# A change to a kernel

A Trainium2 kernel in raw Bass. Each change is traced through the code before it is run; then its result is given, and at the end why.

## The inputs

From the reference program:

~~~python
kernel_name = 'mk_gps_d1_gnn_r8_34b063'
~~~

The reference program's inputs, by name, type and shape:

~~~text
x: float32 [6250, 256]
src: int32 [206250]
dst: int32 [206250]
L0_gnn_W: float32 [256, 256]
L0_gnn_b: float32 [256]
L0_mix_w_qkv: float32 [1536, 256]
L0_mix_w_out: float32 [256, 512]
L0_mix_b_out: float32 [256]
L0_ffn_gate_w: float32 [256, 8]
L0_ffn_gate_b: float32 [8]
L0_ffn_w1: float32 [8, 256, 1024]
L0_ffn_b1: float32 [8, 1024]
L0_ffn_w2: float32 [8, 1024, 256]
L0_ffn_b2: float32 [8, 256]
~~~

## The kernel

This version passes the check below. Parts that the changes do not touch are left out, as marked.

~~~python
import concourse.bass as bass
import numpy as np
from concourse import mybir
from contextlib import ExitStack
# ... lines 5 to 10 stand in the diff
AX = mybir.AxisListType
P = 128
N = 6250
D = 256
DC = D // P
E = 206250
NB = -(-N // P)
NPAD = NB * P
LAST = N - (NB - 1) * P
EP = -(-E // P)
TAIL = E - (P - 1) * EP
HT = 16
NBE = NB + NB % 2
LOW = 64
HIGH = NPAD // LOW
HS = -(-EP // HT)
NT = HS * HT
HBUF = 4
HFIRST = 11
HLEAD = 2
# ... lines 31 to 43 left out
XMAX = E // SLOT + 1
H = 8
DH = 64
INNER = H * DH
IC = INNER // P
NE = 8
FF = 1024
FC = FF // P
# ... lines 52 to 54 left out
CLAST = CAP - (CT - 1) * P
CEVEN = -(-CAP // 2) * 2
HSCALE = 2048.0
TOKW = 2 * D
# ... lines 59 to 67 stand in the diff
G_PAIR, G_FIRST = 5, 3
EB = 7
assert NB % EB == 0
KSTEP = 256.0
# ... lines 72 to 80 left out
def build(nc, x, src, dst, gnn_w, gnn_b, w_qkv, w_out, b_out, gate_w, gate_b, w1, b1, w2, b2, out):
    ctx = ExitStack()
    def sb(name, shape, dt=F32):
        return ctx.enter_context(nc.sbuf_tensor(name, shape, dt))
    def sem(name):
        return ctx.enter_context(nc.semaphore(name))
# ... lines 87 to 92 left out
    def room(stack, name, shape, dt=F32):
        return stack.enter_context(nc.sbuf_tensor(name, shape, dt, side="right"))
    reg_a = room(early, "reg_a", [P, NB * D])
    reg_c = room(early, "reg_c", [P, 8800])
    reg_e = room(early, "reg_e", [P, 4416])
# ... lines 98 to 100 left out
    w1_hi, w1_lo = (room(ctx, f"w1_{n}", [P, DC, FF], F32R) for n in ("hi", "lo"))
    w2_hi, w2_lo = (room(ctx, f"w2_{n}", [P, FC, D], F32R) for n in ("hi", "lo"))
    xT_hi, xT_lo = (room(ctx, f"xT_{n}", [P, DC, CROWS], F32R) for n in ("hi", "lo"))
    y_fine, y_nan = (room(ctx, f"y_{n}", [P, D], I32) for n in ("fine", "nan"))
    reg_b = sb("reg_b", [P, NB * D])
    reg_d = sb("reg_d", [P, 3328])
    xn_all = reg_a[:, 0:NB * D].rearrange("p (t d) -> p t d", t=NB)
# ... lines 108 to 115 left out
    WN = DC * FF
    h_all = reg_b[:, :].bitcast(F16).rearrange("p (t d) -> p t d", t=NB)
    w1_raw = reg_b[:, 0:WN].rearrange("p (c f) -> p c f", c=DC)
    w2_raw = reg_b[:, WN:2 * WN].rearrange("p (f d) -> p f d", f=FC)
    GXN = CT * TOKW
# ... lines 121 to 130 stand in the diff
    head_lo = head_oh[:, 0:P * 16].rearrange("p (t v) -> p t v", t=16)
    head_eq, head_lt = (head_oh[:, (P + k * NBE) * 16:(P + (k + 1) * NBE) * 16].rearrange("p (t v) -> p t v", t=16)
                        for k in range(2))
    src_raw = reg_c[:, 0:NT].bitcast(I32)
# ... lines 135 to 137 left out
    assert 2 * NT <= HBUF * (LOW + HIGH) * HT // 2
    oh_lo, oh_hi = [], []
    for _ in range(HBUF):
# ... lines 141 to 171 left out
    wkv_nat = reg_e[:, 0:2048].rearrange("p (c d) -> p c d", c=8)
    wkv_f = reg_e[:, 0:2048].rearrange("p (c e) -> p c e", c=DC)
    wout_nat = reg_e[:, 2048:3072].rearrange("p (c d) -> p c d", c=DC)
    b1_nat = reg_e[0:NE * FC, 3072:3200]
    kv_mean = reg_e[:, 3200:3232]
    sq = reg_e[:, 0:2048].rearrange("p (m d) -> p m d", m=2)
    k_sb = reg_e[:, 2048:3072].rearrange("p (m d) -> p m d", m=2)
    v_sb = reg_e[:, 3072:4096].rearrange("p (m d) -> p m d", m=2)
    r_sb = reg_e[:, 0:1024].rearrange("p (c d) -> p c d", c=IC)
    bd_sb = reg_e[:, 2048:2560].rearrange("p (c d) -> p c d", c=IC)
# ... lines 182 to 188 stand in the diff
    tiny = reg_e[:, 4096:4416]
    iota_v = sb("iota_v", [P, P], F16)
    iota_h = sb("iota_h", [P, 2 * NB], F16)
    iota_k = sb("iota_k", [P, SLOT])
    ident = sb("ident", [P, P])
# ... lines 194 to 200 stand in the diff
    iota_64 = sb("iota_64", [P, NE * CT])
    rev_8 = sb("rev_8", [P, NE])
    node_0 = sb("node_0", [P, NB])
    node_1 = sb("node_1", [P, NB])
# ... lines 205 to 213 left out
    more_at = sb("more_at", [1, 64], I32)
# ... lines 215 to 218 left out
    deg = sb("deg", [P, NB])
    deg_sd = sb("deg_sd", [P, NB])
    deg_rs = sb("deg_rs", [P, NB])
    wkv_hl = reg_w[:, 0:2048].bitcast(F16).rearrange("p (l c e) -> p l c e", l=2, c=DC)
    wq, woutT = (reg_w[:, k:k + 1024].rearrange("p (c d) -> p c d", c=IC) for k in (2048, 3072))
    mix_hl = sb("mix_hl", [P, 2, DC, D], F16)
    norm_bc, gnn_b_bc = sb("norm_bc", [P, D]), sb("gnn_b_bc", [P, D])
    mix_bc, b_out_bc = sb("mix_bc", [P, D]), sb("b_out_bc", [P, D])
    gate_w_sb = sb("gate_w_sb", [P, DC, NE])
# ... lines 228 to 234 left out
    gw_hl = x_t[:, :, :].rearrange("p m d -> p (m d)").bitcast(F16).rearrange("p (l c d) -> p l c d", l=2, c=DC)
    hist_sb = sb("hist_sb", [LOW, HIGH])
# ... lines 237 to 245 left out
    def small(n=1):
        a = next(names)
        for _ in range(n - 1):
# ... lines 249 to 252 left out
    f_ss, f_nr, f_nc, f_rn, f_sd2, f_rstd = (small(2) for _ in range(6))
    f_bn = [small(6) for _ in range(2)]
    f_mv = small(4).rearrange("p (m s) -> p m s", s=2)
    r_log, r_diff, r_eq, r_exp, r_cum = (small(2 * NE).rearrange("p (m e) -> p m e", m=2) for _ in range(5))
    r_hot = small(NE).bitcast(F16).rearrange("p (m e) -> p m e", m=2)
    r_top, r_first, r_sum, r_prb, r_pos, r_drop, r_base, r_place, r_low, r_high = (small(2) for _ in range(10))
    r_slot, r_low_i, r_high_i = (small(2).bitcast(I32) for _ in range(3))
# ... lines 260 to 262 left out
    bank = [ctx.enter_context(nc.psum_tensor(f"bank{k}", [P, 512], F32)) for k in range(8)]
    kv_ps = (bank[1:3], bank[5:7])
    dots_ps = bank[3]
    kvT_ps = bank[4]
    hw_ps = bank[0][:, 0:D]
    hist_ps = bank[7][0:LOW, 0:HIGH]
    deg_ps = bank[7][:, 128:128 + NB]
    head_ps, end_ps = bank[0][:, 0:NB], bank[7][:, 192:192 + NB]
    degT_ps, more_ps = bank[7][0:NB, 256:384], bank[7][0:1, 384:384 + NB]
# ... lines 272 to 278 stand in the diff
    mix_ps = bank[7][:, :].rearrange("p (m d) -> p m d", m=2)
    r_ps, m_ps, mix_n2 = (bank[1], bank[7]), bank[7], bank[7][:, 0:D]
    gate_ps = bank[7][:, 0:2 * NE].rearrange("p (m e) -> p m e", m=2)
    total_ps = bank[7][:, 0:NE]
    cum_ps = bank[4][:, 384:384 + 2 * NE].rearrange("p (m e) -> p m e", m=2)
# ... lines 284 to 288 left out
    edge_set, end_ready, degin_set, degT_ready, more_set, more_ready, more_out = (
        sem(n) for n in ("edge_set", "end_ready", "degin_set", "degT_ready", "more_set", "more_ready", "more_out"))
    slots_in, key_int, key_mask = sem("slots_in"), sem("key_int"), sem("key_mask")
    in_rt, rin_set = sem("in_rt"), sem("rin_set")
    hi_set, hi16_set, hist_out, deg_ready = sem("hi_set"), sem("hi16_set"), sem("hist_out"), sem("deg_ready")
    wT_ready, wT_out = sem("wT_ready"), sem("wT_out")
    hot_ready, hot_used, hist_done = sem("hot_ready"), sem("hot_used"), sem("hist_done")
    deg_set, deg_rt, deg_ok = sem("deg_set"), sem("deg_rt"), sem("deg_ok")
    ln_act, ln_var, ln_rec, ln_bias, xn_set = (sem(n) for n in ("ln_act", "ln_var", "ln_rec", "ln_bias", "xn_set"))
    edge_pool = sem("edge_pool")
    h_hi, h_lo, h_pool = sem("h_hi"), sem("h_lo"), sem("h_pool")
    dve_pre, b_in, gw_in = sem("dve_pre"), sem("b_in"), sem("gw_in")
    xnT_set, hw_ready, hw_out = sem("xnT_set"), sem("hw_ready"), sem("hw_out")
    passed, base_set, kv_v = sem("passed"), sem("base_set"), sem("kv_v")
    key_set, key_ready, key_out, tiles_set, tile_ready, tile_out = (
        sem(n) for n in ("key_set", "key_ready", "key_out", "tiles_set", "tile_ready", "tile_out"))
# ... lines 305 to 309 left out
    kv_ready, kv_sq, k_out, kv_dve, kv_root, v_out, dots_done = (
        sem(n) for n in ("kv_ready", "kv_sq", "k_out", "kv_dve", "kv_root", "v_out", "dots_done"))
    bd_zero = sem("bd_zero")
    wkv_prep, mix_prep = sem("wkv_prep"), sem("mix_prep")
    WKV = {n: i + 1 for i, n in enumerate((
        "mean_set", "sq_set", "n2_ready", "norm_set", "norm_rt", "unit_set", "unit_hi", "wkv_set"))}
    MIX = {n: i + 1 for i, n in enumerate((
        "bd_set", "r_ready", "r_out", "m_ready", "m_out", "mix_sq_set", "mix_n2_ready", "mix_max", "mix_rt", "mix_unit",
# ... lines 318 to 338 left out
    def main_phase(eng, gnn, prepare, first, second, tail):
        for b in range(3):
            gnn(b, b % 2, lambda place: prepare(b, place))
        def pair(q):
            gnn(q * 2 + 3, 1, lambda place: first(q, place))
            gnn(q * 2 + 4, 0, lambda place: second(q, place))
        pair(0)
        with eng.Fori(1, NQ - 2) as q:
# ... lines 347 to 358 stand in the diff
        return isinstance(q, int) and q == 0
    def fixed(b, n):
        return isinstance(b, int) and b == n
    def blocks_of(q):
        return 1 if isinstance(q, int) and q == NQ else 2
    def apart(eng):
        eng.sem_inc(passed, 1)
    def more_rounds(eng, b, work):
        first = eng.value_load(more_at[0:1, ds(b, 1)], min_val=0, max_val=XMAX)
        last = eng.value_load(more_at[0:1, ds(b + 1, 1)], min_val=0, max_val=XMAX)
        with eng.If(first < last):
            with eng.Fori(first, last) as r:
                work(r)
    def sum_part(s):
# ... lines 373 to 381 stand in the diff
        with eng.Fori(1, NE // 2 - 1) as i:
            for k in range(2):
                expert(i * 2 + k, k, True)
        expert(NE - 2, 0, True)
        expert(NE - 1, 1, False)
    def filled(e, eng):
        return eng.value_load(tokens[0:1, ds(e, 1)], min_val=0, max_val=N)
    def if_filled(eng, count, g, work, signals, also=None):
# ... lines 390 to 392 left out
        with eng.If(count > GROUPS[g][0] * P):
            work()
        with eng.Else():
            for signal, before, n in signals:
                eng.wait_ge(signal, before)
                eng.sem_inc(signal, n)
            if also:
                also()
    def columns(g):
        t0, n = GROUPS[g]
        return slice(t0 * P, min((t0 + n) * P, CEVEN))
# ... lines 404 to 410 left out
    def _(sp):
# ... lines 412 to 419 left out
        sp.dma_start(wkv_nat, wv[:, IC:3 * IC, :]).then_inc(wkv_in, 16)
        sp.dma_start(gw_f, gnn_w.rearrange("(c p) d -> p c d", p=P)).then_inc(gw_in, 16)
        for g, (t, n) in enumerate(XG):
# ... lines 423 to 425 left out
            sp.dma_start(xn_all[:, t:t + n, :],
                         x[t * P:(t + n) * P, :].rearrange("(t p) d -> p t d", p=P)).then_inc(x_in[g], 16)
        sp.dma_start(xn_all[0:LAST, NB - 1, :], x[(NB - 1) * P:N, :]).then_inc(x_in[3], 16)
# ... lines 429 to 432 left out
        sp.dma_start(wq[:, :, :], wv[:, 0:IC, :]).then_inc(w_in2, 16)
        sp.dma_start(gate_w_sb[:, :, :], gate_w.rearrange("(c p) d -> p c d", p=P)).then_inc(w_in2, 16)
        sp.dma_start(gnn_b_bc[:, :], gnn_b.rearrange("(a d) -> a d", a=1).to_broadcast([P, D])).then_inc(b_in, 16)
        sp.dma_start(b_out_bc[:, :], b_out.rearrange("(a d) -> a d", a=1).to_broadcast([P, D])).then_inc(b_in, 16)
        sp.dma_start(gate_b_bc[:, :], gate_b.rearrange("(a d) -> a d", a=1).to_broadcast([P, NE])).then_inc(b_in, 16)
        def pair_rows(rows, q):
            first, n = q * (2 * P), 2 * P
            if blocks_of(q) == 1:
                n = LAST if rows is x or rows is out else P
            rows = rows[ds(first, n), :]
# ... lines 443 to 495 left out
    def _(pool):
        g = nc.gpsimd
        g.memset(src_raw[:, TAIL:NT], NPAD - 1).then_inc(pads_set, 1)
        g.memset(xn_all[:, NB - 1, :], 0.0).then_inc(pads_set, 1)
# ... lines 500 to 534 left out
        g.memset(ones[:, :], 1.0).then_inc(consts, 1)
# ... lines 536 to 548 left out
        def pace():
            q, i = divmod(n_paced[0], G_PAIR)
            if i == 0:
                pool.wait_ge(hot_used, HBUF + HFIRST - 1 + HBUF * q)
# ... lines 553 to 555 left out
        def rows_of(b0):
            for b in range(b0, b0 + EB):
                if b0:
                    pace()
                g.indirect_dma_start(out=dst_rows[:, b, :].bitcast(I32), out_offset=None, in_=dst_table,
                                     in_offset=bass.IndirectOffsetOnAxis(ap=row_i[:, b:b + 1], axis=0)
                                     ).then_inc(rows_in[b0 // EB % 2], 16)
        def starts_of(b0):
            at = slice(b0, b0 + EB)
            pool.wait_ge(rows_in[b0 // EB % 2], 16 * EB * (b0 // EB // 2 + 1))
# ... lines 566 to 569 left out
            while n > 1:
                half = n - n // 2
# ... lines 572 to 575 left out
            g.tensor_copy(edge_i[:, at], edge_0[:, at]).then_inc(edge_set, 1)
        def slots_of(b0):
            pool.wait_ge(edge_set, b0 // EB + 1)
# ... lines 579 to 611 left out
        def block_keys(b, k):
            pool.wait_ge(key_int, b + 1)
            apart(pool)
            g.tensor_copy(key_deg[:, :], deg_k[:, ds(b, 1)])
            g.tensor_copy(key_t[k][:, :, :], key_i).then_inc(key_mask, 1)
            pool.wait_ge(key_mask, b * 2 + 1)
            apart(pool)
            g.tensor_scalar(key_off[:, :], iota_k[:, :], key_deg[:, :], 0.0, ALU.subtract, ALU.max).then_inc(key_mask, 1)
            pool.wait_ge(key_mask, b * 2 + 2)
            apart(pool)
            g.tensor_tensor(key_t[k][:, 0, :], key_t[k][:, 0, :], key_off, ALU.add).then_inc(key_set, 1)
        def h_part(tiles):
            for t in tiles:
# ... lines 625 to 627 left out
                g.tensor_tensor(h_all[:, t, D:2 * D], left, h_all[:, t, 0:D], ALU.subtract).then_inc(h_pool, 1)
                if t > H_POOL[0]:
                    pool.wait_ge(h_pool, t - H_POOL[0])
        pool.wait_ge(degin_set, 3)
        block_keys(0, 0)
        pool.wait_ge(deg_ok, 1)
        pool.wait_ge(hw_out, H_POOL[-1] + 1)
# ... lines 635 to 637 left out
        pool.wait_ge(end_ready, 1)
        pool.wait_ge(more_out, 1)
# ... lines 640 to 647 left out
        def first(q):
# ... lines 649 to 667 left out
        pool.wait_ge(b_in, 48)
# ... lines 669 to 735 left out
    def _(act):
        a = nc.scalar
        act.sem_inc(tile_out, len(tile_ps))
# ... lines 739 to 742 left out
        a.activation(hi16, hi_i.unsqueeze(2).to_broadcast([P, NT, 2]), ACT.Copy).then_inc(hi16_set, 1)
        def weights_out(n):
            act.wait_ge(wT_ready, max(n + 1, 4))
            ps = wT_ps[n]
            if n < 4:
                ins = a.activation(wkv_f[:, :, 2 * n * P:(2 * n + 2) * P].rearrange("p c (m e) -> p m c e", m=2),
                                   ps[:, :].rearrange("p (m c e) -> p m c e", m=2, c=DC), ACT.Copy)
            elif n < 6:
                ins = a.activation(woutT[:, :, (n - 4) * P:(n - 3) * P], ps[:, :].rearrange("p (c d) -> p c d", c=IC),
                                   ACT.Copy)
            else:
                ins = a.activation(b1_cols[:, :], ps[:, 0:NE * FC], ACT.Copy)
            ins.then_inc(wT_out, 1)
        def node_rows(t):
            return xn_all[:, ds(t, 1), :].rearrange("p a d -> p (a d)")
        def ln_means(q):
            for m in range(blocks_of(q)):
                ins = a.activation(ln_junk[m], node_rows(q * 2 + m), ACT.Copy, scale=-1.0 / D, accum_out=ln_nm[:, m:m + 1])
            ins.then_inc(ln_act, 1)
        def ln_vars(q):
# ... lines 763 to 770 left out
            a.activation(ln_sd[:, 0:w], ln_sq[:, 0:w], ACT.Sqrt, bias=eps[:, :], scale=1.0 / D).then_inc(ln_var, 1)
        def ln_rows(q):
            act.wait_ge(ln_bias, q + 1)
            if not fixed(q, 0):
                act.wait_ge(kvT_ready, q)
            apart(act)
            for m in range(blocks_of(q)):
                ins = a.activation(xn_t[:, m, :], node_rows(q * 2 + m), ACT.Identity, bias=ln_nb[:, m:m + 1],
                                   scale=ln_rs[:, m:m + 1])
            ins.then_inc(xn_set, 1)
        def high_T(q):
# ... lines 782 to 784 left out
            a.activation(xnT_t[:, 0, 0:w, :], kvT_ps[:, 0:w * D].rearrange("p (m d) -> p m d", m=w), ACT.Copy,
                         scale=HSCALE).then_inc(kvT_out, 1)
        def kv_squares(q, m):
            act.wait_ge(kv_ready, q * 4 + 2 * m + 1)
            a.activation(sq[:, m, 0:INNER], kv_ps[m][0][:, :], ACT.Square, scale=HSCALE ** -2)
            act.wait_ge(kv_ready, q * 4 + 2 * m + 2)
            a.activation(sq[:, m, INNER:2 * INNER], kv_ps[m][1][:, :], ACT.Square, scale=HSCALE ** -2
                         ).then_inc(kv_sq, 1)
            a.activation(k_sb[:, m, :], kv_ps[m][0][:, :], ACT.Copy, scale=HSCALE ** -2).then_inc(k_out, 1)
            act.wait_ge(hw_ready, q * 2 + m + 1)
            apart(act)
            a.activation(node_rows(q * 2 + m), hw_ps, ACT.Copy).then_inc(hw_out, 1)
        def kv_roots(q, m):
            act.wait_ge(kv_dve, q * 2 + m + 1)
            at = slice(m * 2 * H, (m + 1) * 2 * H)
            a.activation(kv_sd[:, at], kv_var[:, at], ACT.Sqrt, scale=1.0 / DH).then_inc(kv_root, 1)
# ... lines 801 to 804 left out
        def key_evac(b, k):
            act.wait_ge(key_ready, b + 1)
            a.activation(kT[k], twice(key_ps), ACT.Copy).then_inc(key_out, 1)
        def kv_pair(q):
            nxt, stat = after(q, 1), after(q, 2)
            kv_squares(q, 0)
            if nxt is not None:
                ln_rows(nxt)
# ... lines 813 to 823 stand in the diff
        def roots():
            act.wait_ge(deg_set, 1)
# ... lines 826 to 838 stand in the diff
                weights_out(n)
            act.wait_ge(x_in[0], 16)
            ln_means(0)
            ln_vars(0)
            act.wait_ge(gw_in, 16)
            act.wait_ge(wkv_prep, WKV["mean_set"])
            a.activation(wkv_sq, wkv_f, ACT.Square)
            a.activation(gw_sq, gw_f, ACT.Square).then_inc(wkv_prep, 1)
# ... lines 847 to 853 left out
            for n in range(4, 7):
                weights_out(n)
            act.wait_ge(wkv_prep, WKV["unit_set"])
            a.activation(wkv_hl[:, 0], wkv_f, ACT.Copy, scale=HSCALE)
# ... lines 858 to 868 stand in the diff
        def half_out(b, k):
            act.wait_ge(agg_out, b + 1)
            act.wait_ge(agg_done, b + 1)
            apart(act)
            a.activation(agg_lo[:, k, :], agg_ps[k][:, D:2 * D], ACT.Copy, scale=rin[:, ds(b, 1)]).then_inc(agg_half, 1)
        def more(b, k):
            def work(r):
                act.wait_ge(x_keyT, r + 1)
                apart(act)
                a.activation(x_kT, twice(key_ps), ACT.Copy).then_inc(x_keyT_out, 1)
                for s in range(SLOTS):
                    act.wait_ge(x_tile, r * SLOTS + s + 1)
                    apart(act)
# ... lines 882 to 887 stand in the diff
                act.wait_ge(tile_ready, b * SLOTS + s + 1)
                apart(act)
                tile_evac(k, s, s % len(tile_ps)).then_inc(tile_out, 1)
                if s == 0 and not last_block(b):
                    key_evac(b + 1, 1 - k)
                if fin:
                    fin(s)
# ... lines 895 to 901 stand in the diff
                                       ACT.Copy, scale=1.0 / N)
                ins.then_inc(mix_prep, 1)
            if (b, s) == (1, 3):
                act.wait_ge(mix_prep, MIX["m_ready"])
                a.activation(mix_f.rearrange("p c d -> p (c d)"), m_ps[:, :], ACT.Copy).then_inc(mix_prep, 1)
            if (b, s) == (2, 1):
                act.wait_ge(mix_prep, MIX["mix_max"])
                a.activation(mix_bc[:, :], mix_bc[:, :], ACT.Sqrt).then_inc(mix_prep, 1)
            if (b, s) == (2, 8):
                act.wait_ge(mix_prep, MIX["mix_unit"])
                a.activation(mix_hl[:, 0], mix_f, ACT.Copy, scale=HSCALE).then_inc(mix_prep, 1)
        def first(q, s):
            w = blocks_of(q)
            if s == 8:
                act.wait_ge(fin_scaled, q * 2 + 2)
                a.activation(relu_h[:, 0:w, :], g_s[:, 0:w, :], ACT.Relu).then_inc(fin_relu, 1)
            if s == 9:
                act.wait_ge(fin_relu, q + 1)
                for m in range(w):
                    ins = a.activation(sq_junk[m], relu_h[:, m, :], ACT.Square, accum_out=f_ss[:, m:m + 1])
# ... lines 922 to 925 left out
        def second(q, s):
# ... lines 927 to 930 left out
            if s == 9:
                act.wait_ge(fin_xn2T, q + 1)
                a.activation(xn2T[:, 0:w, :], tp_ps[:, 0:w * D].rearrange("p (m d) -> p m d", m=w), ACT.Copy
# ... lines 934 to 937 left out
        def tail():
# ... lines 939 to 941 left out
            for q in (NQ - 1, NQ):
                for s in range(SLOTS):
                    first(q, s)
                for s in range(SLOTS):
                    second(q, s)
        main_phase(act, gnn, prepare, first, second, tail)
        def high_w1(e):
            act.wait_ge(w1_in, (e + 1) * 16)
            a.activation(w1_hi[:, :, :], w1_raw, ACT.Copy).then_inc(w1_hi_set, 1)
        def high_w2(e):
            act.wait_ge(w2_in, (e + 1) * 16)
            a.activation(w2_hi[:, :, :], w2_raw, ACT.Copy).then_inc(w2_hi_set, 1)
        def high_rows(e, ps):
            for p in ps:
                act.wait_ge(xT_ready, e * XG2 + p + 1)
                a.activation(xT_hi[:, :, p * 2 * P:(p + 1) * 2 * P],
                             bank[XB + p % 2][:, :].rearrange("p (c n) -> p c n", c=DC), ACT.Copy).then_inc(xT_hi_set, 1)
# ... lines 959 to 965 left out
        def expert(e, k, more):
            count = filled(e, act)
            def hidden(g):
                at = columns(g)
                w = at.stop - at.start
                for f in range(FC):
# ... lines 972 to 975 left out
                    a.activation(hid_full[f % 2][:, 0:w], bank[f % 4][:, 0:w], ACT.Relu,
                                 bias=b1_cols[:, ds(e * FC + f, 1)]).then_inc(hid_full_set, 1)
                    act.wait_ge(hid_full_set, n + 5)
                    a.activation(hid_hi[:, f, at], hid_full[f % 2][:, 0:w], ACT.Copy).then_inc(hid_hi_set, 1)
            def scale(g):
# ... lines 981 to 1001 left out
    def _(pe):
# ... lines 1003 to 1007 left out
        pe.sem_inc(hot_used, HBUF)
# ... lines 1009 to 1025 left out
        def hist(s, k, last=False):
            pe.wait_ge(hot_ready, s + 1)
            for t in range(HT):
                ins = t_.matmul(hist_ps, oh_lo[k][:, t, :], oh_hi[k][:, t, :], start=False,
                                stop=last and t == HT - 1)
            ins.then_inc(hist_done if last else hot_used, 1)
        def column_norms():
# ... lines 1033 to 1035 left out
            for h in range(2):
                for c in range(DC):
                    t_.matmul(wkv_n2[h][:, :], ones[:, :], wkv_sq[:, c, h * INNER:(h + 1) * INNER], start=(c == 0),
                              stop=(c == DC - 1))
            for c in range(DC):
                ins = t_.matmul(gw_n2, ones[:, :], gw_sq[:, c, :], start=(c == 0), stop=(c == DC - 1))
            ins.then_inc(wkv_prep, 1)
        def early_steps():
            pe.wait_ge(consts, 3)
            t_.matmul(hist_ps, zeros16[:, 0:LOW], zeros16[:, 0:HIGH], start=True, stop=False)
# ... lines 1046 to 1055 left out
            for s in range(HFIRST):
                hist(s, s % HBUF)
# ... lines 1058 to 1065 left out
                if s == 8:
                    pe.wait_ge(wkv_prep, WKV["norm_set"])
                    t_.matmul(dots_ps[:, :], zeros16[:, 0:P], zeros16[:, 0:512], start=True, stop=False
                              ).then_inc(dots_done, 2)
            pe.wait_ge(wkv_prep, WKV["wkv_set"])
            pe.wait_ge(wT_out, 7)
        def tiles_T(q):
            w = blocks_of(q)
            pe.wait_ge(xn_set, q + 1)
            if fixed(q, NQ):
# ... lines 1076 to 1080 left out
        def thirds(out_ps, m, right):
            for n, (lx, lw) in enumerate(HALVES):
                for c in range(DC):
                    ins = t_.matmul(out_ps, xnT_t[:, lx, m, c * P:(c + 1) * P], right(lw, c), start=(n + c == 0),
                                    stop=(n == 2 and c == DC - 1))
            return ins
        def kv_rows(q, m):
# ... lines 1088 to 1091 left out
            if not (fixed(q, 0) and m == 0):
                pe.wait_ge(hw_out, q * 2 + m)
            thirds(hw_ps, m, lambda l, c: gw_hl[:, l, c, :]).then_inc(hw_ready, 1)
        def kv_sums(q, m):
            pe.wait_ge(k_out, q * 2 + m + 1)
            pe.wait_ge(v_out, q * 2 + m + 1)
            for c in range(IC):
                ins = t_.matmul(dots_ps[:, c * P:(c + 1) * P], v_sb[:, m, c * P:(c + 1) * P],
                                k_sb[:, m, c * P:(c + 1) * P], start=False, stop=(fixed(q, NQ) and c == IC - 1))
            ins.then_inc(dots_done, 1)
        def kv_pair(q, beside):
            kv_rows(q, 0)
            if not fixed(q, 0):
                kv_sums(q - 1, 1)
            beside(0)
            if not fixed(q, NQ):
                kv_rows(q, 1)
                tiles_T(q + 1)
                beside(1)
            kv_sums(q, 0)
            beside(2)
            beside(3)
# ... lines 1114 to 1121 stand in the diff
            ins.then_inc(deg_ready, 1)
            pe.wait_ge(edge_set, NB // EB)
            t_.matmul(end_ps, next_row, edge_0[:, 0:NB], start=True, stop=False)
            t_.matmul(end_ps, next_col, edge_0[:, 1:NB + 1], start=False, stop=True).then_inc(end_ready, 1)
        def keys_T(lo, hi):
            for w, of in enumerate((lo, hi)):
                for half in range(2):
                    ins = t_.matmul(key_ps[half * 64:half * 64 + 64, w, :], of, ident16[:, half * 64:half * 64 + 64],
                                    start=True, stop=True)
            return ins
        def block_keys(b, k):
            pe.wait_ge(key_set, b + 1)
# ... lines 1134 to 1159 stand in the diff
                        ins = t_.matmul(m_ps[:, d * D:(d + 1) * D], wq[:, c, d * P:(d + 1) * P], r_sb[:, c, :],
                                        start=(c == 0), stop=(c == IC - 1))
                ins.then_inc(mix_prep, 1)
            if (b, s) == (1, 10):
                pe.wait_ge(mix_prep, MIX["mix_sq_set"])
                for c in range(DC):
                    ins = t_.matmul(mix_n2, ones[:, :], mix_sq[:, c, :], start=(c == 0), stop=(c == DC - 1))
                ins.then_inc(mix_prep, 1)
        def build(c, s, bk):
            for i in range(GROUP):
                ins = t_.matmul(tile_ps[bk][:, i * 2 * NB:(i + 1) * 2 * NB], lo_ring[c][:, s % CG * GROUP + i, :],
                                hi_ring[c][:, s % CG * GROUP + i, :], start=True, stop=True)
            return ins
        def sum_up(k, parts, first=False):
            for h in parts:
                ins = t_.matmul(agg_ps[k][:, :], AT[k][:, h, :], h_all[:, h, :], start=(first and h == 0), stop=False)
            return ins
        def more(b, k):
            def work(r):
                pe.wait_ge(x_key, r + 1)
                pe.wait_ge(key_out, NB if fixed(b, NB - 1) or fixed(b, NB - 2) else b + 3)
                apart(pe)
                keys_T(x_keys[:, 0, :], x_keys[:, 1, :]).then_inc(x_keyT, 1)
                pe.wait_ge(tile_out, NB * SLOTS + len(tile_ps) if fixed(b, NB - 1) else b * SLOTS + (2 * SLOTS + len(tile_ps)))
# ... lines 1184 to 1195 left out
        def gnn(b, k, fin):
            for s in range(SLOTS):
                if s % CG == 0:
                    pe.wait_ge(tiles_set, b * CHUNKS + (s // CG + 1))
                pe.wait_ge(tile_out, b * SLOTS + (s + 1))
                apart(pe)
                build(s // CG, s, s % len(tile_ps)).then_inc(tile_ready, 1)
                if s == 0 and not last_block(b):
                    if k == 0:
                        fin(-1)
                    block_keys(b + 1, 1 - k)
                if not fixed(b, 0) and sum_part(s):
                    if s == 1:
                        pe.wait_ge(tile_out, b * SLOTS + len(tile_ps))
# ... lines 1210 to 1215 stand in the diff
                more(b - 1, 1 - k)
        def first(q, s):
            w = blocks_of(q)
# ... lines 1219 to 1222 left out
            if s == 4:
                if fixed(q, 0):
                    pe.wait_ge(mix_prep, MIX["mix_set"])
# ... lines 1226 to 1231 left out
        def second(q, s):
# ... lines 1233 to 1240 left out
            if s == 11:
                pe.wait_ge(fin_xn2T_out, q + 1)
                for m in range(w):
                    for c in range(DC):
                        ins = t_.matmul(gate_ps[:, m, :], xn2T[:, m, c * P:(c + 1) * P], gate_w_sb[:, c, :],
                                        start=(c == 0), stop=(c == DC - 1))
# ... lines 1247 to 1262 left out
        def tail():
            for s in range(5):
                first(NQ - 1, s)
            pe.wait_ge(tile_out, NB * SLOTS + len(tile_ps))
# ... lines 1267 to 1269 left out
            for s in range(5, SLOTS):
                first(NQ - 1, s)
            for s in range(SLOTS):
                second(NQ - 1, s)
            for s in range(SLOTS):
                first(NQ, s)
# ... lines 1276 to 1281 left out
        main_phase(pe, gnn, prepare, first, second, tail)
        def rows_T(e, k, ps):
            for p in ps:
                if fixed(e, 0):
# ... lines 1286 to 1290 left out
                for i in range(2):
                    for c in range(DC):
# ... lines 1293 to 1333 left out
    def _(dve):
        v_ = nc.vector
# ... lines 1336 to 1343 left out
        v_.memset(more_at[:, :], 0).then_inc(base_set, 1)
# ... lines 1345 to 1370 left out
        def early_steps():
            groups = wkv_f.rearrange("p c (h d) -> p (c h) d", d=DH)
            wkv_heads = wkv_f.rearrange("p c (h d) -> p c h d", d=DH)
            for s in range(HFIRST + HLEAD):
# ... lines 1375 to 1379 left out
                if s == 1:
                    dve.wait_ge(wT_out, 4)
                    link(v_.tensor_reduce(out=kv_mean, in_=groups, op=ALU.add, axis=AX.X))
                    link(v_.tensor_scalar(kv_mean, kv_mean, 1.0 / DH, None, ALU.mult))
                    v_.tensor_tensor(groups, groups, kv_mean.unsqueeze(2).to_broadcast([P, 2 * DC * H, DH]),
                                     ALU.subtract).then_inc(wkv_prep, 1)
                    ln_scale(0)
                if s == 4:
                    dve.wait_ge(wkv_prep, WKV["n2_ready"])
                    for h in range(2):
                        ins = v_.tensor_reduce(out=kv_max[:, h * H:(h + 1) * H],
                                               in_=wkv_n2[h][:, :].rearrange("p (h d) -> p h d", d=DH), op=ALU.max,
# ... lines 1392 to 1395 left out
                if s == 5:
                    dve.wait_ge(wkv_prep, WKV["norm_rt"])
                    v_.reciprocal(kv_inv, kv_sd[:, 0:2 * H])
                    v_.reciprocal(kv_eps, kv_max)
                    link(v_.reciprocal(gw_inv, norm_bc[:, :]))
                    v_.tensor_scalar(kv_eps, kv_eps, EPS * DH, None, ALU.mult)
                    v_.tensor_tensor(wkv_heads, wkv_heads,
                                     kv_inv.unsqueeze(1).unsqueeze(3).to_broadcast([P, DC, 2 * H, DH]), ALU.mult)
                    v_.tensor_tensor(gw_f, gw_f, gw_inv.unsqueeze(1).to_broadcast([P, DC, D]), ALU.mult
# ... lines 1405 to 1407 left out
                if s == 7:
                    dve.wait_ge(wkv_prep, WKV["unit_hi"])
                    v_.scalar_tensor_tensor(wkv_hl[:, 1], wkv_f, HSCALE, wkv_hl[:, 0], ALU.mult, ALU.subtract)
                    v_.scalar_tensor_tensor(gw_hl[:, 1], gw_f, HSCALE, gw_hl[:, 0], ALU.mult, ALU.subtract
                                            ).then_inc(wkv_prep, 1)
        def ln_scale(q):
            w = blocks_of(q)
            dve.wait_ge(ln_var, q + 1)
            v_.reciprocal(ln_rs[:, 0:w], ln_sd[:, 0:w]).then_inc(ln_rec, 1)
# ... lines 1417 to 1423 left out
        def variances(q, m):
            at = slice(m * 2 * H, (m + 1) * 2 * H)
            dve.wait_ge(kv_sq, q * 2 + m + 1)
            v_.tensor_reduce(out=kv_var[:, at], in_=sq[:, m, :].rearrange("p (g d) -> p g d", d=DH), op=ALU.add,
# ... lines 1428 to 1430 left out
        def scaled_v(q, m):
            at = slice(m * 2 * H, (m + 1) * 2 * H)
            dve.wait_ge(kv_root, q * 2 + m + 1)
            v_.reciprocal(kv_rs[:, at], kv_sd[:, at]).then_inc(kv_v, 1)
# ... lines 1435 to 1439 left out
            dve.wait_ge(dots_done, q * 2 + m + 1)
            v_.tensor_tensor(v_sb[:, m, :].rearrange("p (h d) -> p h d", d=DH),
                             kv_ps[m][1][:, :].rearrange("p (h d) -> p h d", d=DH),
                             sc.unsqueeze(2).to_broadcast([P, H, DH]), ALU.mult).then_inc(v_out, 1)
        def kv_pair(q, beside):
            if not fixed(q, NQ):
# ... lines 1446 to 1450 left out
            if not fixed(q, NQ):
                variances(q, 1)
                low_T(q + 1)
                beside(2)
                scaled_v(q, 1)
# ... lines 1456 to 1465 stand in the diff
            v_.tensor_scalar(rin[:, :], deg_in[:, :], 1.0, None, ALU.max).then_inc(degin_set, 1)
            v_.tensor_scalar(deg_k[:, :], deg_in[:, :], KSTEP, -KSTEP / 2, ALU.mult, ALU.add).then_inc(degin_set, 1)
        def key_halves(b):
            apart(dve)
            src_b = slot_src[:, ds(b, 1), :].rearrange("p a j -> p (a j)")
            v_.tensor_scalar(key_i[:, 0, :], src_b, P - 1, None, ALU.bitwise_and)
            v_.tensor_scalar(key_i[:, 1, :], src_b, 7, None, ALU.logical_shift_right).then_inc(key_int, 1)
        def rounds():
            dve.wait_ge(degT_ready, 1)
            link(v_.tensor_reduce(out=most[:, :], in_=degT_ps, op=ALU.max, axis=AX.X))
# ... lines 1476 to 1490 stand in the diff
            key_halves(0)
            dve.wait_ge(base_set, 4)
            dve.wait_ge(consts, 19)
            dve.wait_ge(deg_ok, 1)
        def chunk(k, c, ring):
            g0 = c * CHUNK
            marks(lo_ring[ring], iota_v[:, :], kT[k][:, 0, g0:g0 + CHUNK, :], ALU.is_equal)
# ... lines 1498 to 1531 stand in the diff
            dve.wait_ge(agg_half, b + 1)
            apart(dve)
            v_.scalar_tensor_tensor(agg_s[:, k, :], agg_ps[k][:, 0:D], rin[:, ds(b, 1)], agg_lo[:, k, :],
# ... lines 1535 to 1559 left out
        def gnn(b, k, fin):
            for c in range(CHUNKS):
                if c == 0:
                    if not fixed(b, 0):
                        dve.wait_ge(tile_ready, b * SLOTS)
                    chunk(k, CHUNKS - 1, RING - 1).then_inc(tiles_set, 1)
                elif not fixed(b, NB - 1):
# ... lines 1567 to 1569 left out
                    chunk(1 - k, c - 1, c - 1).then_inc(tiles_set, 1)
                if c == 0 and not fixed(b, 0) and not fixed(b, 1):
                    agg_evac(b - 2, k)
                if c == 1 and not fixed(b, NB - 1) and not fixed(b, NB - 2):
                    dve.wait_ge(key_set, b + 2)
                    key_halves(b + 2)
                fin(c)
            if not fixed(b, 0):
# ... lines 1578 to 1583 left out
        def prepare(b, c):
            if (b, c) == (1, 1):
                dve.wait_ge(mix_prep, MIX["m_out"])
                v_.tensor_tensor(mix_sq, mix_f, mix_f, ALU.mult).then_inc(mix_prep, 1)
            if (b, c) == (1, 3):
                dve.wait_ge(mix_prep, MIX["mix_n2_ready"])
                v_.tensor_scalar(mix_bc[:, :], mix_n2, TINY, None, ALU.max).then_inc(mix_prep, 1)
            if (b, c) == (2, 1):
                dve.wait_ge(mix_prep, MIX["mix_rt"])
                link(v_.reciprocal(mix_inv, mix_bc[:, :]))
                v_.tensor_scalar(mix_bc[:, :], mix_bc[:, :], HSCALE ** -2, None, ALU.mult)
                v_.tensor_tensor(mix_f, mix_f, mix_inv.unsqueeze(1).to_broadcast([P, DC, D]), ALU.mult
                                 ).then_inc(mix_prep, 1)
            if (b, c) == (2, 3):
                dve.wait_ge(mix_prep, MIX["mix_hi"])
                v_.scalar_tensor_tensor(mix_hl[:, 1], mix_f, HSCALE, mix_hl[:, 0], ALU.mult, ALU.subtract
                                        ).then_inc(mix_prep, 1)
        def first(q, c):
# ... lines 1602 to 1737 left out
        def expert(e, k, more):
            count = filled(e, dve)
            def low_hidden(g):
                at = columns(g)
                for f in range(FC):
# ... lines 1743 to 1745 left out
                    if g == 0 and f in (1, 3):
                        half = slice((f // 2) * (FC // 2), (f // 2 + 1) * (FC // 2))
# ... lines 1748 to 1811 left out
~~~

## The check

Each version is built for the chip and then run in the instruction-level simulator with its race detector on. The run must end, and the outputs must be finite and agree with the reference within bounds. A version can fail by a data race, a semaphore race, a deadlock, NaN or inf, wrong values, a read of memory that it has not written, or a refusal by the build. The simulator fills memory that was never written with NaN and refuses most reads of bytes that still belong to an earlier tile.

## Change 1, to the kernel above

~~~diff
--- before.py
+++ after.py
@@ -5,6 +5,7 @@
 F32 = mybir.dt.float32
 F32R = mybir.dt.float32r
 F16 = mybir.dt.float16
+BF16 = mybir.dt.bfloat16
 I32 = mybir.dt.int32
 ALU = mybir.AluOpType
 ACT = mybir.ActivationFunctionType
@@ -59,9 +60,11 @@
 NQ = NB // 2
 EPS = 1e-5
 KV_C = 22
-H_LATE = {KV_C: (*range(24, 37),), KV_C + 1: (*range(37, 40), *range(10)), NQ: (10, 11, *range(40, NB))}
+H_LATE = {KV_C: (*range(24, 36),), KV_C + 1: (*range(36, 40), *range(9)), NQ: (9, 10, 11, *range(40, NB))}
 H_POOL = range(12, 24)
 N_LATE = sum(len(t) for t in H_LATE.values())
+H_TILES = 3
+N_TILES = N_LATE - len(H_LATE[NQ]) + H_TILES
 assert HFIRST + HBUF * KV_C + HLEAD == HS and KV_C + 2 == NQ
 assert sorted((*H_POOL, *(t for ts in H_LATE.values() for t in ts))) == [*range(NB)]
 assert all(t < 2 * q + 2 for q, ts in H_LATE.items() for t in ts)
@@ -121,10 +124,11 @@
     gx = [reg_b[:, 2 * WN + k * GXN:2 * WN + (k + 1) * GXN].rearrange("p (c d) -> p c d", c=CT) for k in range(2)]
     dst_rows = reg_b[:, 0:NB * ROW].rearrange("p (b j) -> p b j", b=NB)
     o = NB * ROW
-    wkv_sq = reg_b[:, o:o + 2048].rearrange("p (c e) -> p c e", c=DC)
+    wkv_sq = reg_b[:, o:o + 1024].bitcast(BF16).rearrange("p (c e) -> p c e", c=DC)
     o += 2048
     g = o + (P + 2 * NBE) * 8
-    gw_f, gw_sq = (reg_b[:, g + k * 512:g + (k + 1) * 512].rearrange("p (c d) -> p c d", c=DC) for k in range(2))
+    gw_f = reg_b[:, g:g + 512].rearrange("p (c d) -> p c d", c=DC)
+    gw_sq = reg_b[:, g + 512:g + 768].bitcast(BF16).rearrange("p (c d) -> p c d", c=DC)
     gw_inv = reg_b[:, g + 1024:g + 1024 + D]
     assert g + 1024 + D <= NB * D
     head_oh = reg_b[0:SP_, o:g].bitcast(F16)
@@ -182,7 +186,7 @@
     agg_s, g_s, relu_h, mixed = (reg_e[:, k * 2 * D:(k + 1) * 2 * D].rearrange("p (m d) -> p m d", m=2)
                                   for k in range(4))
     tok_t = reg_e[:, 2048:2048 + 2 * TOKW].rearrange("p (m d) -> p m d", m=2)
-    mix_f, mix_sq = relu_h, mixed
+    mix_f, mix_sq = relu_h, reg_e[:, 1536:1792].bitcast(BF16).rearrange("p (c d) -> p c d", c=DC)
     mix_inv = reg_e[:, 2560:2560 + D]
     xn2T = reg_e[:, 3072:3584].rearrange("p (m d) -> p m d", m=2)
     sq_junk = [reg_e[:, 3584 + k * D:3584 + (k + 1) * D] for k in range(2)]
@@ -194,7 +198,7 @@
     ident16 = sb("ident16", [P, P], F16)
     utri = sb("utri", [P, P])
     utri16, ones16 = sb("utri16", [P, P], F16), sb("ones16", [P, P], F16)
-    ones = sb("ones", [P, P])
+    ones = sb("ones", [P, P], BF16)
     zeros16 = sb("zeros16", [1, 512], F16)
     zeros32 = sb("zeros32", [P, D])
     iota_128 = sb("iota_128", [P, P])
@@ -272,7 +276,7 @@
     wkv_n2, gw_n2 = bank[1:3], bank[3][:, 0:D]
     wT_ps = (*bank[1:7], bank[4])
     agg_ps = bank[0:2]
-    tile_ps = [bank[k] for k in (2, 3, 5, 6)]
+    tile_ps = [bank[k] for k in (2, 5, 6, 3)]
     key_ps = bank[4][:, 0:2 * TILES].rearrange("p (w t) -> p w t", w=2)
     inv_ps = bank[4][:, 256:256 + 2 * NE * CT]
     tp_ps = bank[7]
@@ -347,12 +351,11 @@
             pair(q)
         pair(NQ - 2)
         tail()
-    def kv_phase(eng, early_steps, pair, after_hist, late_pair):
+    def kv_phase(eng, early_steps, pair, late_pair):
         early_steps()
         pair(0)
         with eng.Fori(1, KV_C) as i:
             pair(i)
-        after_hist()
         for i in range(KV_C, NQ + 1):
             late_pair(i)
     def first_pair(q):
@@ -373,9 +376,10 @@
         return range((s - 1) * NB // (SLOTS - 1), s * NB // (SLOTS - 1)) if s else range(0)
     def last_block(b):
         return fixed(b, NB - 1)
-    def h_tiles(q):
+    def h_tiles(q, half):
         first = sum(len(t) for p, t in H_LATE.items() if p < q)
-        return [(first + j, t) for j, t in enumerate(H_LATE[q])]
+        cut = H_TILES if q == NQ else len(H_LATE[q]) // 2
+        return [(first + j, t) for j, t in enumerate(H_LATE[q]) if (j >= cut) == half]
     def each_expert(eng, expert):
         for k in range(2):
             expert(k, k, True)
@@ -813,11 +817,15 @@
             kv_roots(q, 0)
             if stat is not None:
                 ln_means(stat)
+            if fixed(q, NQ - 1):
+                h_high(q, 0)
             if nxt is not None:
                 kv_squares(q, 1)
                 if fixed(q, NQ - 1):
                     key_evac(0, 0)
                 high_T(nxt)
+                if fixed(q, KV_C):
+                    roots()
                 kv_roots(q, 1)
             if stat is not None:
                 ln_vars(stat)
@@ -826,13 +834,18 @@
             a.activation(deg_sd[:, :], deg[:, :], ACT.Sqrt, scale=HSCALE ** 2).then_inc(deg_rt, 1)
             act.wait_ge(degin_set, 2)
             a.activation(in_sd[:, :], rin[:, :], ACT.Sqrt, scale=HSCALE ** 2).then_inc(in_rt, 1)
-            act.wait_ge(deg_ok, 1)
-            act.wait_ge(edge_set, NB // EB)
+        def h_high(q, half):
+            for _, t in h_tiles(q, half):
+                act.wait_ge(hw_out, t + 1)
+                a.activation(h_all[:, t, 0:D], xn_all[:, t, :], ACT.Copy, scale=deg_rs[:, t:t + 1]).then_inc(h_hi, 1)
         def late_pair(q):
             kv_pair(q)
-            for _, t in h_tiles(q):
-                act.wait_ge(hw_out, t + 1)
-                a.activation(h_all[:, t, 0:D], xn_all[:, t, :], ACT.Copy, scale=deg_rs[:, t:t + 1]).then_inc(h_hi, 1)
+            if q == KV_C:
+                act.wait_ge(deg_ok, 1)
+                act.wait_ge(edge_set, NB // EB)
+            if q != NQ - 1:
+                h_high(q, 0)
+            h_high(q, 1)
         def early_steps():
             act.wait_ge(consts, 6)
             for n in range(4):
@@ -858,11 +871,9 @@
             a.activation(gw_hl[:, 0], gw_f, ACT.Copy, scale=HSCALE).then_inc(wkv_prep, 1)
             for g in range(1, 4):
                 act.wait_ge(x_in[g], 16)
-        kv_phase(act, early_steps, kv_pair, roots, late_pair)
-        act.wait_ge(h_lo, N_LATE)
-        act.wait_ge(h_pool, len(H_POOL))
-        act.wait_ge(more_out, 1)
-        act.wait_ge(rin_set, 1)
+        kv_phase(act, early_steps, kv_pair, late_pair)
+        act.wait_ge(h_lo, N_TILES)
+        act.wait_ge(h_pool, 1)
         def tile_evac(k, s, bk):
             return a.activation(AT[k].rearrange("p h (w t) -> p h w t", w=2)[:, :, :, s * GROUP:(s + 1) * GROUP],
                                 tile_ps[bk][:, 0:GROUP * 2 * NB].rearrange("p (t w h) -> p h w t", w=2, t=GROUP), ACT.Copy)
@@ -882,6 +893,10 @@
                     tile_evac(k, s, 0).then_inc(x_tile_out, 1)
             more_rounds(act, b, work)
         def gnn(b, k, fin):
+            if fixed(b, 1):
+                act.wait_ge(h_pool, len(H_POOL))
+                act.wait_ge(more_out, 1)
+                act.wait_ge(rin_set, 1)
             if not fixed(b, 0) and not fixed(b, 1):
                 half_out(b - 2, k)
             for s in range(SLOTS):
@@ -895,7 +910,7 @@
             if not fixed(b, 0):
                 more(b - 1, 1 - k)
         def prepare(b, s):
-            if (b, s) == (0, 6):
+            if (b, s) == (0, 9):
                 act.wait_ge(mix_prep, MIX["r_ready"])
                 for m in range(2):
                     ins = a.activation(r_sb[:, 2 * m:2 * m + 2, :].rearrange("p c d -> p (c d)"), r_ps[m][:, :],
@@ -1114,8 +1129,6 @@
         def hist_pair(q):
             kv_pair(q, lambda k: hist(q * HBUF + (HFIRST + k), (HFIRST + k) % HBUF))
         def degrees():
-            for s in range(HS - HLEAD, HS):
-                hist(s, s % HBUF, s == HS - 1)
             pe.wait_ge(hist_out, 1)
             for half, move in enumerate((ident[0:LOW, :], up_64)):
                 ins = t_.matmul(deg_ps, move, hist_sb[:, half:HIGH:2], start=(half == 0), stop=(half == 1))
@@ -1134,26 +1147,32 @@
             keys_T(key_t[k][:, 0, :], key_t[k][:, 1, :]).then_inc(key_ready, 1)
         def late_pair(q):
             def beside(k):
-                if (q, k) == (KV_C, 2):
+                if (q, k) == (KV_C, 0):
+                    for s in range(HS - HLEAD, HS):
+                        hist(s, s % HBUF, s == HS - 1)
+                if (q, k) == (KV_C, 1):
+                    degrees()
+                if (q, k) == (NQ - 1, 0):
+                    block_keys(0, 0)
+                if (q, k) == (NQ - 1, 1):
                     pe.wait_ge(degin_set, 1)
                     t_.transpose(degT_ps, deg_in[:, :], ident[:, :]).then_inc(degT_ready, 1)
-                if (q, k) == (NQ - 1, 0):
-                    block_keys(0, 0)
-                if (q, k) == (NQ - 1, 3):
+                if (q, k) == (NQ, 3):
                     pe.wait_ge(more_set, 1)
                     t_.matmul(more_ps, more_r[:, :], utri[0:NB, 0:NB], start=True, stop=True).then_inc(more_ready, 1)
             kv_pair(q, beside)
-        kv_phase(pe, early_steps, hist_pair, degrees, late_pair)
+        kv_phase(pe, early_steps, hist_pair, late_pair)
         pe.wait_ge(w_in2, 16)
-        pe.wait_ge(mix_prep, MIX["bd_set"])
-        pe.wait_ge(more_out, 1)
         def prepare(b, s):
             if (b, s) == (0, 2):
+                pe.wait_ge(mix_prep, MIX["bd_set"])
+            if (b, s) == (0, 5):
+                pe.wait_ge(more_out, 1)
                 for c in range(IC):
                     ins = t_.matmul(r_ps[c // 2][:, c % 2 * D:(c % 2 + 1) * D], bd_sb[:, c, :], woutT[:, c, :],
                                     start=True, stop=True)
                 ins.then_inc(mix_prep, 1)
-            if (b, s) == (0, 8):
+            if (b, s) == (0, 12):
                 pe.wait_ge(mix_prep, MIX["r_out"])
                 for d in range(DC):
                     for c in range(IC):
@@ -1210,6 +1229,9 @@
                         apart(pe)
                         pe.wait_ge(agg_out, b)
                         apart(pe)
+                        if fixed(b, 1):
+                            pe.wait_ge(h_lo, N_LATE)
+                            pe.wait_ge(h_pool, len(H_POOL))
                     sum_up(1 - k, sum_part(s), True)
                 fin(s)
             if not fixed(b, 0):
@@ -1456,10 +1478,11 @@
                 beside(3)
         def hist_pair(q):
             kv_pair(q, lambda k: hot(q * HBUF + (HFIRST + HLEAD + k), (HFIRST + HLEAD + k) % HBUF))
-        def block_ends():
+        def block_iota():
             v_.tensor_copy(iota_h[0:64, :], iota_v[0:64, 0:2 * NB])
             v_.tensor_scalar(iota_h[64:P, :], iota_v[64:P, 0:2 * NB], -float(NB), None, ALU.add
                              ).then_inc(base_set, 1)
+        def block_ends():
             dve.wait_ge(end_ready, 1)
             v_.tensor_tensor(deg_in[:, :], end_ps, edge_0[:, 0:NB], ALU.subtract).then_inc(degin_set, 1)
             dve.wait_ge(degin_set, 1)
@@ -1476,15 +1499,22 @@
             link(v_.tensor_scalar(most_i[:, :], most[:, :], float(SLOT - 1), None, ALU.add))
             link(v_.tensor_scalar(most_i[:, :], most_i[:, :], SLOT.bit_length() - 1, None, ALU.logical_shift_right))
             v_.tensor_scalar(more_r[:, :], most_i[:, :], -1.0, 0.0, ALU.add, ALU.max).then_inc(more_set, 1)
-        def degrees():
-            dve.wait_ge(hist_done, 1)
-            v_.tensor_copy(hist_sb[:, :], hist_ps).then_inc(hist_out, 1)
-            dve.wait_ge(deg_ready, 1)
-            dve.wait_ge(end_ready, 1)
-            v_.tensor_scalar(deg[:, :], deg_ps, 1.0, None, ALU.max).then_inc(deg_set, 1)
-            dve.wait_ge(deg_rt, 1)
-            v_.reciprocal(deg_rs[:, :], deg_sd[:, :]).then_inc(deg_ok, 1)
-            block_ends()
+        def degrees(k):
+            if k == 0:
+                dve.wait_ge(hist_done, 1)
+                v_.tensor_copy(hist_sb[:, :], hist_ps).then_inc(hist_out, 1)
+            if k == 1:
+                block_iota()
+            if k == 2:
+                dve.wait_ge(deg_ready, 1)
+                dve.wait_ge(end_ready, 1)
+                v_.tensor_scalar(deg[:, :], deg_ps, 1.0, None, ALU.max).then_inc(deg_set, 1)
+                block_ends()
+            if k == 3:
+                dve.wait_ge(deg_rt, 1)
+                v_.reciprocal(deg_rs[:, :], deg_sd[:, :]).then_inc(deg_ok, 1)
+                keys_begin()
+        def keys_begin():
             dve.wait_ge(in_rt, 1)
             v_.reciprocal(rin[:, :], in_sd[:, :]).then_inc(rin_set, 1)
             dve.wait_ge(slots_in, 16 * NB)
@@ -1498,34 +1528,46 @@
             return marks(hi_ring[ring], iota_h[:, :], kT[k][:, 1, g0:g0 + CHUNK, :], ALU.is_equal)
         def late_pair(q):
             def beside(k):
+                if q == KV_C:
+                    degrees(k)
+                if q == NQ - 1 and k == 1:
+                    h_low(q, 0)
                 if q == NQ:
                     if k == 0:
                         dve.wait_ge(key_out, 1)
                     chunk(0, k, k).then_inc(tiles_set, 1)
             kv_pair(q, beside)
-            for n, t in h_tiles(q):
+            if q == KV_C:
+                h_low(q, 0)
+                dve.wait_ge(key_set, 1)
+                key_halves(1)
+            if q < NQ:
+                h_low(q, 1)
+            if q == NQ - 1:
+                rounds()
+            if q == NQ:
+                h_low(q, 0)
+                mix_input()
+                dve.wait_ge(more_ready, 1)
+                v_.tensor_copy(more_at[0:1, 1:NB + 1], more_ps).then_inc(more_out, 1)
+                chunk(0, 2, 2).then_inc(tiles_set, 1)
+                h_low(q, 1)
+        def h_low(q, half):
+            for n, t in h_tiles(q, half):
                 dve.wait_ge(h_hi, n + 1)
                 v_.scalar_tensor_tensor(h_all[:, t, D:2 * D], xn_all[:, t, :], deg_rs[:, t:t + 1], h_all[:, t, 0:D],
                                         ALU.mult, ALU.subtract).then_inc(h_lo, 1)
-            if q == KV_C:
-                rounds()
-            if q == NQ - 1:
-                dve.wait_ge(key_set, 1)
-                key_halves(1)
-                dve.wait_ge(more_ready, 1)
-                v_.tensor_copy(more_at[0:1, 1:NB + 1], more_ps).then_inc(more_out, 1)
-        kv_phase(dve, early_steps, hist_pair, degrees, late_pair)
-        chunk(0, 2, 2).then_inc(tiles_set, 1)
-        dve.wait_ge(dots_done, NB + 2)
-        v_.memset(bd_sb, 0.0).then_inc(bd_zero, 1)
-        dve.wait_ge(bd_zero, 1)
-        for half in range(2):
-            r = slice(half * DH, (half + 1) * DH)
-            ins = v_.tensor_copy(bd_sb[r, :, r], dots_ps[r, :].rearrange("p (c d) -> p c d", c=IC)[:, :, r])
-        ins.then_inc(mix_prep, 1)
+        def mix_input():
+            dve.wait_ge(dots_done, NB + 2)
+            v_.memset(bd_sb, 0.0).then_inc(bd_zero, 1)
+            dve.wait_ge(bd_zero, 1)
+            for half in range(2):
+                r = slice(half * DH, (half + 1) * DH)
+                ins = v_.tensor_copy(bd_sb[r, :, r], dots_ps[r, :].rearrange("p (c d) -> p c d", c=IC)[:, :, r])
+            ins.then_inc(mix_prep, 1)
+        kv_phase(dve, early_steps, hist_pair, late_pair)
+        dve.wait_ge(b_in, 48)
         dve.wait_ge(more_out, 1)
-        dve.wait_ge(b_in, 48)
-        dve.wait_ge(h_lo, N_LATE)
         def agg_evac(b, k):
             if not fixed(b, 0) and not fixed(b, 1):
                 dve.wait_ge(fin_scaled, b - k)
~~~

### Trace

1. The diff in order.
- BF16 name added. H_LATE re-cut; H_TILES = 3 and N_TILES added.
- `wkv_sq`, `gw_sq`, `mix_sq` and `ones` become BF16.
- `tile_ps` goes from banks (2,3,5,6) to (2,5,6,3).
- `kv_phase` loses `after_hist`; `h_tiles` gets halves.
- ACT: `roots()` moves inside `kv_pair(KV_C)`; `h_high` is split; waits before `gnn` shrink to `h_lo >= N_TILES` and `h_pool >= 1`, the full h_pool, more_out and rin_set waits going to b = 1. The r_sb copy moves to (0,9).
- PE: last hists, degrees, degT and more_ps are redistributed over `beside`; the bd_set and more_out waits move to (0,2) and (0,5); h_lo/h_pool waits are added at b = 1.
- DVE: degrees, keys, rounds, h_low and mix_input are redistributed; the `h_lo >= N_LATE` wait goes.

2. Do the tile lists still cover everything? NB = 49, NQ = 24, KV_C = 22. Lists: 24..35 (12), 36..39 with 0..8 (13), 9,10,11 with 40..48 (12). The sum is 37, plus 12 in H_POOL = 49. The bounds t < 2q+2 hold: 35 < 46, 39 < 48, 48 < 50. N_TILES = 37 - 12 + 3 = 28. Halves: 6/6, 6/7, 3/9. ACT and DVE walk them in the same order, so `h_hi >= n + 1` numbers the right tile.

3. BF16 sizes: `wkv_sq` has 1024 words = 2048 elements = DC*1024; `gw_sq` has 256 words = 512; `mix_sq` covers 1536:1792 = 512 elements, clear of `mix_f` at 1024:1536. Each printed matmul with `ones` has a BF16 partner. Other uses of `ones` could stand in omitted lines; beside its memset, none is printed. Do rounded squares hurt values? `kv_inv` multiplies whole heads and `kv_eps` comes from the same maximum; `mix_inv` is paired with `mix_bc`. These norms are scales that are carried along, and each sums 256 squares, so rounding barely reaches the result. `mix_sq` is an elementwise product, not a low-precision accumulation.

4. Does PE in KV_C cycle with the other queues? PE: kv_rows(22,0), kv_sums(21,1), then hists 99 and 100. DVE makes hots up to 13 + 4*21 + 3 = 100 in the loop, so they exist. DVE `degrees(0)` waits hist_done and sets hist_out. PE: kv_rows(22,1), tiles_T(23), then `degrees()` waits hist_out and edge_set 7; Pool makes the latter, paced by hot_used, all of whose increments precede it. DVE: variances(22,1), low_T(23), `degrees(2)` sets deg_set, then degin_set 1, 2, 3. ACT has already issued kv_squares(22,1) and high_T(23) before `roots()`, so DVE reaches `degrees(2)`. ACT then does kv_roots(22,1), which feeds scaled_v(22,1), and DVE goes on to `degrees(3)`. No cycle.

5. Bank 7 in the same pair: hist_ps is read by DVE before hist_out, which PE awaits before deg_ps. DVE reads deg_ps only after deg_ready and end_ready. The next PE write there is degT at (23,1), after `degin_set >= 1`, which is the increment of the end_ps read, itself behind the deg_ps read on a queue the Trainium skill's PSUM page calls strict FIFO. more_ps waits more_set, which follows the degT read. r_ps[1] waits more_out. Each handover of bank 7 has its wait.

6. Pair 23. ACT `h_high(23,0)` takes tiles 36..39, 0, 1; hw_out is 47 after kv_squares(23,0), above the 40 needed. It follows kv_roots(23,0), which needs variances(23,0). DVE waits for it in `beside(1)`. The order of the five omitted DVE lines is not printed; `hist_pair` uses every k from 0 to 3, so 0 and 1 lie there with the first block's steps. ln_rows(24) needs ln_bias from the same early part. `rounds()` waits degT_ready, which PE signals at (23,1) before DVE's end of pair.

7. Keys: `key_halves(0)` gives key_int 1; Pool reads `key_i` and ends with key_set 1. `key_halves(1)` at the end of pair 22 waits `key_set >= 1`, so the overwrite is ordered. PE block_keys(0,0) stays at (23,0), and key_evac stays ahead of high_T.

8. Pair 24. PE calls beside(0), (2), (3); (24,3) waits more_set, already made. DVE: chunks 0 and 1, h_low of tiles 9, 10, 11, mix_input with `dots_done >= 51` (2 + 49 sums), then more_ready. bd_sb overlays k_sb, whose last PE reader incremented dots_done. tiles_set rises in the order 0, 1, 2, then chunk 3 in gnn(0).

9. Does gnn(0) overwrite dots_ps before it is copied? Tile banks for s = 0..3 are 2, 5, 6, 3. Banks 2, 5 and 6 were kv_ps, whose readers signalled k_out and v_out to kv_sums. Bank 3 comes at s = 3; `fin(2)` has waited bd_set by then. With the old order it would be s = 1; the re-ordering matches the moved wait. m_ps at (0,12) waits r_out, made at ACT (0,9), after r_ready at PE (0,5). s = 12 exists: key_ps and CHUNKS imply 16 slots.

10. What do the shrunken ACT waits guard? The placement of AT is omitted. Its size is 49*128 fp16 = 3136 words, 12.25 xn tiles. If it overlays xn_all from the start, AT[0] needs tiles 0..12 dead: 0..8 and 9, 10, 11 are inside h_lo 28, tile 12 is `h_pool >= 1`. AT[1] would reach into tile 24: b = 1 waits all of h_pool, and tile 24 is in h_lo. The numbers fit exactly.

11. Who orders h_all for PE? The first sum_up is at b = 1, s = 1 (range(0,3)); just before it PE waits `h_lo >= 37` and `h_pool >= 12`. Every h_lo follows its h_hi, so both halves of every tile are complete.

12. more_at: PE waits at (0,5), ACT at gnn(1), DVE before gnn; the first `more` runs in b = 1. The reciprocal in rin is first used by ACT at b = 2, after rin_set. `block_iota` still brings base_set its one count before the wait for 4.

13. Weighing: no printed step fails. The riskiest access is the build into bank 3 at b = 0, s = 3 over dots_ps; `pe.wait_ge(mix_prep, MIX["bd_set"])` at (0,2) closes it. Next is AT[0] over live xn tiles, answered by `h_lo >= N_TILES` with `h_pool >= 1`. Omitted uses of `ones` and the omitted placements remain the doubt. The forecast is a pass.

Verdict before the run: it passes the check (chance of passing: 77 in 100).

### Result

The version passed the check. It also gave the right result on a Trainium2 chip.

## Why change 1 passed

A near version failed with a data race:

~~~text
PsumBankConflict: PSUM bank conflict (core 0): PE WRITE(bank7) and the earlier DVE READ(bank7) both use PSUM bank 7, partitions 0-31, and nothing orders them: the earlier instruction is DVE instruction #606 and engine PE is only synchronized with DVE instructions through #605.
Prior Instruction I-14055 : DVE TensorCopy wait:S[more_ready]>=1 out=[dt.int32@more_at_set+1:[[64, 1], [1, 49]]] in=[dt.float32@bank7_set+384:[[512, 1], [1, 49]]]  update:S[more_out]++1
[cut]
~~~

From that version to this one:

~~~diff
--- before.py
+++ after.py
@@ -1168,4 +1168,5 @@
                 pe.wait_ge(mix_prep, MIX["bd_set"])
             if (b, s) == (0, 5):
+                pe.wait_ge(more_out, 1)
                 for c in range(IC):
                     ins = t_.matmul(r_ps[c // 2][:, c % 2 * D:(c % 2 + 1) * D], bd_sb[:, c, :], woutT[:, c, :],
@@ -1173,5 +1174,4 @@
                 ins.then_inc(mix_prep, 1)
             if (b, s) == (0, 12):
-                pe.wait_ge(more_out, 1)
                 pe.wait_ge(mix_prep, MIX["r_out"])
                 for d in range(DC):
~~~

The weak point is bank 7, which `more_ps` and `r_ps[1]` share. `more_ps` is `bank[7][0:1, 384:384 + NB]`, and the `r_ps` products for c = 2 and 3 write columns 0:256 and 256:512 of the same bank.

The change makes DVE run `mix_input()` first. That raises bd_set. Only afterwards does DVE wait for more_ready and copy `more_ps` to `more_at` with `.then_inc(more_out, 1)`. PE's `pe.wait_ge(mix_prep, MIX["bd_set"])` at (0, 2) therefore says nothing about that copy. `pe.wait_ge(more_out, 1)` at (0, 5), ahead of the `r_ps` matmuls, orders it.

The near version had this wait only at (0, 12), after those matmuls. Its message names the DVE TensorCopy from bank 7 + 384, instruction #606, with PE synchronized only through #605, likely the bd_sb copy that raises bd_set. The PE write is not named, but is likely a `r_ps[1]` matmul.

The deciding rule is in the Trainium skill's PSUM page: two engines on one bank and quadrant must be ordered, whatever the address. The message enforces the same. Here c = 3 would also overwrite the columns being copied.

The pre-change kernel waited for more_out before the whole gnn phase. The passing version's chip run was right; the near version on a chip is not run.

The trace in hindsight. The forecast was right. Step 5 decided it with "r_ps[1] waits more_out", the very pair in the near version's message. It did not say that bd_set is raised before the copy, and step 13 ranked bank 3 as riskier.



Step 6 guessed where DVE's omitted lines call `beside(0)` and `beside(1)`. Steps 9 and 11 assumed 16 slots, which gives `range(0,3)`; SLOTS is not printed. Step 10 guessed that AT overlays xn_all from its start. Step 3 left unseen uses of `ones` open. The pass settles that none of these breaks the check. It does not confirm the assumed placement or slot count.

To carry over. When a wait moves later and the other engine's steps are reordered, list every tensor name that shares the PSUM bank. Check that the semaphore awaited before the next write is raised after the last read of that bank, not by an earlier instruction on the reader's queue.
